# A change to a kernel

A Trainium2 kernel in raw Bass. Each change is traced through the code before it is run; then its result is given, and at the end why.

## The inputs

From the reference program:

~~~python
kernel_name = 'mk_seq_postln_d2_jaxref_r8_8b5587'
~~~

The reference program's inputs, by name, type and shape:

~~~text
L0_attn_x: float32 [16, 256, 128]
L0_attn_Wq: float32 [128, 128]
L0_attn_Wk: float32 [128, 128]
L0_attn_Wv: float32 [128, 128]
L0_attn_Eq: float32 [129, 8]
L0_attn_Ek: float32 [129, 8]
L0_attn_Ev: float32 [129, 8]
L0_ffn_Wqkv: float32 [6, 128, 3072]
L0_ffn_q_scale: float32 [6, 64]
L0_ffn_k_scale: float32 [6, 64]
L0_ffn_Wo: float32 [6, 1024, 128]
L0_ffn_ln_g: float32 [6, 128]
L0_ffn_ln_b: float32 [6, 128]
L0_ffn_W1: float32 [6, 128, 682]
L0_ffn_b1: float32 [6, 682]
L0_ffn_W2: float32 [6, 341, 128]
L0_ffn_b2: float32 [6, 128]
L1_attn_Wqkv: float32 [128, 384]
L1_attn_bqkv: float32 [384]
L1_attn_Wout: float32 [128, 128]
L1_attn_bout: float32 [128]
L1_ffn_gate_w: float32 [128, 8]
L1_ffn_w1: float32 [8, 128, 64]
L1_ffn_b1: float32 [8, 64]
L1_ffn_w2: float32 [8, 64, 128]
L1_ffn_b2: float32 [8, 128]
~~~

## The kernel

This version passes the check below. Parts that the changes do not touch are left out, as marked.

~~~python
from contextlib import ExitStack
import numpy as np
import concourse.bass as bass
from concourse import mybir
F32 = mybir.dt.float32
BF16 = mybir.dt.bfloat16
F32R = mybir.dt.float32r
ALU = mybir.AluOpType
ACT = mybir.ActivationFunctionType
AX = mybir.AxisListType
P = 128
B, S, D = 16, 256, 128
LT = S // P
NT = B * LT
H, HD = 16, 8
SCALE_A = 1.0 / HD ** 0.5
# ... lines 17 to 19 left out
LB = P // HD
NLB = P // LB
NG, GC = 4, P // 4
TABW = NREX - LB + 1
DEPTH, BH, BD, WIN = 6, 16, 64, 32
# ... lines 25 to 43 left out
    part, channel = p[:, None, None] // GC, p[:, None, None] % GC
# ... lines 45 to 51 left out
    half = np.arange(0, BD, 2, dtype=f)
# ... lines 53 to 78 left out
    at, count = {}, {}
    bank_of = {name: k % banks for k, name in enumerate(orders["loop"])}
    for part, order in orders.items():
        at[part], count[part] = {}, [0] * banks
# ... lines 83 to 87 left out
    first, loop = count["first"], count["loop"]
# ... lines 89 to 93 left out
def build_program(nc, T, out, stop=99):
    ctx = ExitStack()
    with ctx:
        def sb(stack, name, shape, dt=F32):
            return stack.enter_context(nc.sbuf_tensor(name, shape, dt))
        def sem(name):
            return ctx.enter_context(nc.semaphore(name))
# ... lines 101 to 106 left out
        gmask = sb(ctx, "gmask", [P, LB])
        ones = sb(ctx, "ones", [P, P])
        neghalf = sb(ctx, "neghalf", [P, LB])
        pause = sb(ctx, "pause", [P, 1])
        xcur = sb(ctx, "xcur", [P, LT, D])
        xT = sb(ctx, "xT", [P, S])
        psum = ctx.enter_context(nc.psum_tensor("psum", [P, 8, 512], F32))
        bank = [psum[:, i, :] for i in range(8)]
# ... lines 115 to 119 left out
        with ExitStack() as st:
# ... lines 121 to 251 left out
            x_copied, ring_full, ring_free = sem("a_x_copied"), [sem("a_ring_full0"), sem("a_ring_full1")], \
# ... lines 253 to 255 left out
            turn_full, turn_out, diag_ok, high_ok, queries_ok, values_ok = (
# ... lines 257 to 260 left out
            with nc.Block() as block:
# ... lines 262 to 279 left out
                def _(pe):
                    def sequence(part, b):
                        def room(name):
                            r, number = ring_fill(part, b, name)
                            pe.wait_ge(ring_free[r], number)
                            return ring[r], ring_full[r]
                        def out_of(name):
                            r, number = ring_fill(part, b, name)
                            pe.wait_ge(ring_free[r], number + 1)
                        def turn_x():
                            pe.wait_ge(x_copied, 1 if part == "first" else b + 2)
                            r, full = room("x")
                            for t in range(LT):
                                last = nc.tensor.transpose(r[:, t * P:(t + 1) * P], xcur[:, t, :], ident[:, :])
                            last.then_inc(full, 1)
                        def project_groups(names, rep):
                            for name in names:
                                r, full = room(name)
                                for j in range(2):
                                    last = nc.tensor.matmul(r[:, j * S:(j + 1) * S],
                                                            rep[:, 2 * name[1] + j, :, :].rearrange("p a c -> p (a c)"),
                                                            xT[:, :], start=(j == 0), stop=(j == 1), skip_group_check=True)
                                last.then_inc(full, 1)
                        def project_v():
                            r, full = room("v")
                            for t in range(LT):
                                last = nc.tensor.matmul(r[:, t * D:(t + 1) * D], xT[:, t * P:(t + 1) * P], wv[:, :],
                                                        start=(t == 0), stop=(t == 1), skip_group_check=True)
                            last.then_inc(full, 1)
                        def spread_block(name):
                            if name is None:
                                return
                            sums, parts, of = (sum_q, q_next, qs) if name[0] == "qb" else (sum_k, k_parts, ks)
# ... lines 313 to 330 left out
                        def scores(s, blocks=()):
                            lt, hq = s // 4, s % 4
# ... lines 333 to 339 left out
                            for mt in range(LT):
                                o = score[s % 2][:, mt, :].rearrange("p (h m) -> p h m", h=4)
                                hs = slice(hq * 4, hq * 4 + 4)
                                nc.tensor.matmul(o, q_parts[:, hq, lt * P:(lt + 1) * P], k_diag[:, hs, mt * P:(mt + 1) * P],
                                                 start=True, stop=False, skip_group_check=True)
                                for n in range(NLB):
                                    blk = mt * NLB + n
                                    v = lt * P - blk * LB + S - LB
                                    nc.tensor.matmul(o[:, :, n * LB:(n + 1) * LB], eq_tab[:, v:v + P],
                                                     k_blk[:, hs, blk * LB:(blk + 1) * LB], start=False, stop=False,
                                                     skip_group_check=True)
# ... lines 351 to 370 left out
                        def outputs(g):
                            pe.wait_ge(turn_out, b * 8 + 2 * g + 2)
                            lt, hh = g // 2, g % 2
                            if g == 0:
                                pe.wait_ge(values_ok, b + 1)
                            for n, name in enumerate(y(g)):
                                r, full = room(name)
                                for j in range(2):
                                    blk = lt * NLB + 2 * n + j
                                    for mt in range(LT):
                                        w = probsT[:, mt, 2 * n + j, :, :].rearrange("p h l -> p (h l)")
                                        c = hh * (1 + VW)
                                        last = nc.tensor.matmul(r[:, j * YW:(j + 1) * YW], w, values[:, mt, blk, c:c + YW],
                                                                start=(j == 0 and mt == 0), stop=(j == 1 and mt == 1),
                                                                skip_group_check=True)
# ... lines 386 to 395 left out
                        ahead = part == "loop"
# ... lines 397 to 435 left out
                def _(act):
                    def sequence(part, b):
                        def take(name):
                            r, number = ring_fill(part, b, name)
                            act.wait_ge(ring_full[r], number)
                            return ring[r], ring_free[r]
                        def turned_x():
                            r, free = take("x")
                            nc.scalar.copy(xT[:, :], r[:, 0:S]).then_inc(free, 1)
                        def high_parts(names, parts):
                            for name in names:
                                r, _ = take(name)
                                nc.scalar.copy(parts[:, 2 * name[1]:2 * name[1] + 2, :],
                                               r.rearrange("p (g s) -> p g s", g=2)).then_inc(high_ok, 1)
                        def next_queries():
                            for name in qs:
                                r, number = ring_fill(part, b, name)
                                act.wait_ge(ring_free[r], number + 1)
                            nc.scalar.copy(q_parts[:, :, :], q_next[:, :, :].bitcast(F32)).then_inc(queries_ok, 1)
                        def projected_v():
                            r, free = take("v")
                            nc.scalar.copy(v_next[:, :, :].rearrange("p t c -> p (t c)"), r[:, 0:LT * D]).then_inc(free, 1)
# ... lines 458 to 469 left out
                        def exps(s):
                            act.wait_ge(bias_ok, b * 8 + s + 1)
                            for h in range(4):
                                last = nc.scalar.activation(
                                    probs[:, s % 2, h, :].rearrange("p (t m) -> p t m", t=LT),
                                    score[s % 2][:, :, h * P:(h + 1) * P], ACT.Exp,
                                    bias=nbias[:, s % 2, h:h + 1], scale=SCALE_A)
                            last.then_inc(exp_done, 1)
# ... lines 478 to 483 left out
                        if part == "first":
                            turned_x()
                            high_parts(qs, q_next)
                            high_parts(ks, k_parts)
                            projected_v()
                            next_queries()
                            next_values()
                            return
                        ahead = part == "loop"
                        exps(0)
                        if ahead:
                            turned_x()
                        for s in range(1, 8):
                            exps(s)
                            if s == 3 and ahead:
                                projected_v()
                            if s < 7:
                                turns(s - 1)
                            if s == 1 and ahead:
# ... lines 503 to 513 stand in the diff
                        sequence("loop", b)
                    sequence("last", B - 1)
                @block.vector
                def _(dve):
                    for f in ring_free:
                        dve.sem_inc(f, 1)
                    def sequence(part, b):
                        def take(name):
                            r, number = ring_fill(part, b, name)
                            dve.wait_ge(ring_full[r], number)
                            return ring[r], ring_free[r]
                        def maxima(s):
# ... lines 526 to 530 left out
                            nc.vector.tensor_scalar(nbias[:, s % 2, :], nmax[:, s % 2, :], -SCALE_A, None,
                                                    ALU.mult).then_inc(bias_ok, 1)
                        def low_parts(names, parts, rows):
                            for name in names:
                                r, free = take(name)
                                dve.wait_ge(high_ok, (0 if part == "first" else b * 4 + 4)
                                            + (qs + ks).index(name) + 1)
                                gs = slice(2 * name[1], 2 * name[1] + 2)
                                for at in rows:
                                    last = nc.vector.tensor_tensor(parts[at, gs, :],
                                                                   r[at].rearrange("p (g s) -> p g s", g=2),
                                                                   parts[at, gs, :].bitcast(F32), ALU.subtract)
                                last.then_inc(free, 1)
                        def blocks(names, blk):
                            for name in names:
                                r, free = take(name)
                                nc.vector.tensor_tensor(
                                    blk[:, 2 * name[1]:2 * name[1] + 2, :].rearrange("p h (n l) -> p (h n) l", l=LB),
                                    r.rearrange("p (n l) -> p n l", l=LB),
                                    gmask[:, None, :].broadcast_to((P, 2 * S // LB, LB)), ALU.mult).then_inc(free, 1)
                        def relative_keys(lt):
                            for name in rk(lt):
# ... lines 553 to 555 left out
                                nc.vector.tensor_tensor(
# ... lines 557 to 559 left out
                                    ALU.add).then_inc(free, 1)
                        def outputs(g):
                            for n, name in enumerate(y(g)):
# ... lines 563 to 565 left out
                                nc.vector.tensor_tensor(ymask[:, 2 * n:2 * n + 2, :], r[:, :, 1 - hh:YW - hh],
                                                        own[:, None, hh * VW:hh * VW + 24 * HD]
                                                        .broadcast_to((P, 2, 24 * HD)), ALU.mult).then_inc(ymask_ok, 1)
# ... lines 569 to 571 left out
                            nc.vector.tensor_reduce(ysum[:, :, :], ymask[:, :, :].rearrange("p n (g d) -> p n d g", d=HD),
                                                    AX.X, ALU.add).then_inc(ysum_ok, 1)
                            dve.wait_ge(ysum_ok, b * 4 + g + 1)
                            nc.vector.tensor_tensor(yout[:, bass.ds(b * 4 + g, 1), :].rearrange("p a (n d) -> p (a n) d", d=HD),
                                                    ysum[:, :, :], rsum[:, g % 2, :, None].broadcast_to((P, 8, HD)),
                                                    ALU.mult).then_inc(yout_ok, 1)
# ... lines 578 to 584 left out
                        ahead = part == "loop"
# ... lines 586 to 620 left out
                def _(sp):
                    with sp.Fori(0, B) as b:
                        for g in range(4):
                            lt, hh = g // 2, g % 2
# ... lines 625 to 703 left out
        with ExitStack() as st:
# ... lines 705 to 722 left out
            rot, qk = sb(st, "b_rot", [P, 2, 16, BD]), sb(st, "b_qk", [P, 2, 16, BD])
# ... lines 724 to 744 left out
            x_copied, x_full, hi_done, lo_done = sem("b_x_copied"), sem("b_x_full"), sem("b_hi_done"), sem("b_lo_done")
# ... lines 746 to 821 left out
            with nc.Block() as block:
# ... lines 823 to 879 left out
                        def room(part, b, name):
                            i, number = ring_fill(part, l, b, name)
                            pe.wait_ge(ring_free[i], number)
                            return ring[i], ring_full[i]
                        def out_of(part, b, name):
                            i, number = ring_fill(part, l, b, name)
                            pe.wait_ge(ring_free[i], number + 1)
                        def turn_x(seq):
                            pe.wait_ge(x_copied, 16 * (seq + 1))
                            for t in range(LT):
                                last = nc.tensor.transpose(bank[0][:, t * P:(t + 1) * P], xcur[:, t, :], ident[:, :])
                            last.then_inc(x_full, 1)
# ... lines 892 to 1091 left out
                def _(act):
                    with act.Fori(0, DEPTH) as l:
# ... lines 1094 to 1098 left out
                        def take(part, b, name):
                            i, number = ring_fill(part, l, b, name)
                            act.wait_ge(ring_full[i], number)
                            return ring[i], ring_free[i]
# ... lines 1103 to 1137 left out
                        def exps(s, m):
                            act.wait_ge(sub_done, m)
                            if s % 2:
                                nc.scalar.activation(pp[:, :, P - WIN:P], pp0[:, :, :], ACT.Exp)
                            nc.scalar.activation(pr[:, s % 2, :, :], pr[:, s % 2, :, :], ACT.Exp).then_inc(exp_done, 1)
# ... lines 1143 to 1165 left out
                        def gates(i, q):
                            for k, c in ((0, 0), (0, 1), (2, 2)):
# ... lines 1168 to 1170 left out
                                last = nc.scalar.activation(gel[0:w, q, c, :], r, ACT.Gelu,
                                                            bias=b1[0:w, 3 + c:4 + c])
# ... lines 1173 to 1190 left out
                def _(dve):
# ... lines 1192 to 1196 left out
                    with dve.Fori(0, DEPTH) as l:
# ... lines 1198 to 1203 left out
                        def take(part, b, name):
                            i, number = ring_fill(part, l, b, name)
                            dve.wait_ge(ring_full[i], number)
                            return ring[i], ring_free[i]
# ... lines 1208 to 1256 left out
                        def residual(part, b, s, m):
                            r, free = take(part, b, ("w", s))
                            xt = X[:, bass.ds(b * 2 * LT + s // SEQ * LT + s % 2, 1), :].rearrange("p a c -> p (a c)")
                            nc.vector.tensor_tensor(xt, r[:, 0:D], xt, ALU.add).then_inc(x_attn, 1)
                            dve.wait_ge(x_attn, m + 1)
                            dve.sem_inc(free, 1)
                        def normalise(part, b, s, m):
                            for half in range(2):
                                r, free = take(part, b, (f"o{half}", s))
                                r4 = r[:, 0:4 * (BD + 1)].rearrange("p (h d) -> p h d", h=4)
                                hs = slice(4 * half, 4 * half + 4)
                                nc.vector.reciprocal(rs[:, hs], r4[:, :, BD]).then_inc(rs_done, 1)
                                dve.wait_ge(rs_done, 2 * (m - 1) + half + 1)
                                nc.vector.tensor_tensor(o[:, hs, :], r4[:, :, 0:BD],
                                                        rs[:, hs, None].broadcast_to((P, 4, BD)),
                                                        ALU.mult).then_inc(o_done, 1)
                                dve.wait_ge(o_done, 2 * (m - 1) + half + 1)
                                dve.sem_inc(free, 1)
# ... lines 1275 to 1295 left out
                        def norm_x(part, i, pair, q):
# ... lines 1297 to 1307 left out
                            nc.vector.tensor_scalar(fvar[:, q, :], mv[:, q, :, 1], EPS, None,
                                                    ALU.add).then_inc(var_done, 1)
                        def scale_x(part, i, pair, q):
# ... lines 1311 to 1313 left out
                            for t in range(LT):
                                nc.vector.tensor_scalar(xn[:, q, t, :], xs[:, t, :], mv[:, q, t, 0:1],
                                                        frstd[:, q, t:t + 1], ALU.subtract,
                                                        ALU.mult).then_inc(xn_done, 1)
                            dve.wait_ge(xn_done, n * 4 + 2 * q + 2)
                            dve.sem_inc(fr_free[q], 1)
# ... lines 1320 to 1331 left out
                        def pair_residual(part, i, q):
                            dve.wait_ge(fr_full[q], pair_fill(part, l, i, "out"))
                            xt = X[:, bass.ds(i * 2 * LT + q * LT, LT), :]
                            nc.vector.tensor_tensor(xt, fring[q][:, 0:S].rearrange("p (t c) -> p t c", t=LT), xt,
                                                    ALU.add).then_inc(x_ffn, 1)
                            dve.wait_ge(x_ffn, B + (l * NP + i) * 2 + q + 1)
                            dve.sem_inc(fr_free[q], 1)
                        def pair_slot(part, i):
                            ahead = {"first": 0, "loop": i + 1, "last": None}[part]
                            if part != "last":
                                for q in range(2):
                                    norm_x(part, i, ahead, q)
                                for q in range(2):
                                    scale_x(part, i, ahead, q)
# ... lines 1346 to 1350 left out
                        dve.wait_ge(wf_ld, (l + 1) * 16 * N_WF)
                        pair_slot("first", 0)
                        with dve.Fori(0, NP - 1) as i:
                            pair_slot("loop", i)
                        pair_slot("last", NP - 1)
        layer_norm("ln2", residual=XR)
        if stop == 2:
# ... lines 1358 to 1372 stand in the diff
            nmax = sb(st, "c_nmax", [P, 2, 4])
            rsum = sb(st, "c_rsum", [P, H])
            o = sb(st, "c_o", [P, H, HD])
            oT = sb(st, "c_oT", [P, P])
            ld = sem("c_ld")
            with nc.Block() as block:
                @block.sync
                def _(sp):
# ... lines 1381 to 1395 stand in the diff
                @block.vector
# ... lines 1397 to 1404 stand in the diff
            CSLOTS = {"first": range(-4, 0), "loop": range(NSC), "last": range(NSC)}
# ... lines 1406 to 1420 stand in the diff
                        fills.append(("w", j // 4))
                return fills
# ... lines 1423 to 1430 stand in the diff
            with nc.Block() as block:
                @block.gpsimd
                def _(pool):
                    with pool.Fori(0, B // 2) as b:
# ... lines 1435 to 1445 stand in the diff
                    def slots(part, b):
                        def room(name):
                            _, number = misc_fill(part, b, name)
                            pe.wait_ge(misc_free, number)
                            return misc
                        def out_of(name):
                            _, number = misc_fill(part, b, name)
                            pe.wait_ge(misc_free, number + 1)
                        def turn_x(q, seq):
                            pe.wait_ge(x_copied, seq + 1)
                            r = room(("x", q))
# ... lines 1457 to 1469 stand in the diff
                                last = nc.tensor.matmul(r[:, t * D:(t + 1) * D], xT[:, t * P:(t + 1) * P],
                                                        wqkv_c[:, 2 * D:3 * D], start=(t == 0), stop=(t == 1),
                                                        skip_group_check=True)
                            last.then_inc(misc_full, 1)
                        def scores(s, m):
                            q, lt, hq = s // CS, s % CS // 4, s % 4
                            if cvalid(part, s - 2):
                                pe.wait_ge(exp_done, m - 2)
# ... lines 1478 to 1488 stand in the diff
                                    mask = mask_in if mt == lt else mask_all
                                    last = nc.tensor.matmul(sc.rearrange("p (h m) -> p h m", h=4), ident80[:, :],
                                                            mask[:, None, :].broadcast_to((P, 4, P)),
                                                            start=False, stop=True, skip_group_check=True)
                            last.then_inc(score_full, 1)
                        def turn(s, m):
                            pe.wait_ge(exp_done, m)
                            if cvalid(part, s - 1):
# ... lines 1497 to 1502 left out
                        def outputs(s, m):
                            q, hq, tile = s // CS, s % 4, s // 4
                            pe.wait_ge(turn_out, m)
                            if hq == 0 and not (part == "first"):
                                pe.wait_ge(o_ok, b * 4 + tile)
                            for h in range(4):
                                hh = hq * 4 + h
                                for mt in range(LT):
                                    last = nc.tensor.matmul(o_bank[:, hh * (HD + 1):(hh + 1) * (HD + 1)],
                                                            probsT[:, s % 2, mt, h, :], vones[:, q % 2, mt, hh, :],
                                                            start=(hh == 0 and mt == 0), stop=(hh == H - 1 and mt == 1),
                                                            skip_group_check=True)
                            if hq == 3:
                                last.then_inc(o_full, 1)
                        def turn_outputs(tile):
                            pe.wait_ge(o_ok, b * 4 + tile + 1)
                            r = room(("oT", tile))
                            nc.tensor.transpose(r[:, 0:P], o[:, :, :].rearrange("p h d -> p (h d)"),
                                                ident[:, :]).then_inc(misc_full, 1)
                        def project_out(tile):
                            out_of(("oT", tile))
                            r = room(("w", tile))
                            nc.tensor.matmul(r[:, 0:D], oT[:, :], wout[:, :], start=True, stop=False)
                            nc.tensor.matmul(r[:, 0:D], ones[0:1, :], bias_o[:, :], start=False,
# ... lines 1527 to 1533 stand in the diff
                                scores(j + 4, m + 4)
                            if cvalid(part, j + 3):
                                turn(j + 3, m + 3)
# ... lines 1537 to 1547 stand in the diff
                                turn_outputs((j + 1) // 4)
                            if j % 4 == 3 and cvalid(part, j):
                                project_out(j // 4)
                    slots("first", 0)
                    with pe.Fori(0, B // 2 - 1) as b:
                        slots("loop", b)
                    slots("last", B // 2 - 1)
                @block.scalar
                def _(act):
                    def slots(part, b):
                        def take(name):
                            _, number = misc_fill(part, b, name)
                            act.wait_ge(misc_full, number)
# ... lines 1561 to 1572 stand in the diff
                                last = nc.scalar.activation(
                                    probs[:, s % 2, h, :].rearrange("p (t m) -> p t m", t=LT),
                                    score[s % 2][:, :, h * P:(h + 1) * P], ACT.Exp, bias=nmax[:, s % 2, h:h + 1])
                            last.then_inc(exp_done, 1)
                        def turns(s, m):
                            act.wait_ge(turn_full, m)
                            for mt in range(LT):
                                last = nc.scalar.copy(probsT[:, s % 2, mt, :, :],
                                                      turned[mt].rearrange("p (h l) -> p h l", h=4))
# ... lines 1582 to 1600 stand in the diff
                    slots("last", B // 2 - 1)
                @block.vector
                def _(dve):
                    dve.sem_inc(misc_free, 1)
                    def slots(part, b):
                        def take(name):
                            _, number = misc_fill(part, b, name)
                            dve.wait_ge(misc_full, number)
                        def maxima(s, m):
                            dve.wait_ge(score_full, m)
# ... lines 1611 to 1616 stand in the diff
                                                    misc[:, 0:LT * D].rearrange("p (t h d) -> p t h d", t=LT, h=H),
                                                    bias_v[:, :].rearrange("p (h d) -> p h d", h=H)[:, None, :, :]
                                                    .broadcast_to((P, LT, H, HD)), ALU.add).then_inc(misc_free, 1)
                        def normalise(tile):
                            n = b * 4 + tile + 1
                            dve.wait_ge(o_full, n)
                            r3 = o_bank[:, 0:H * (HD + 1)].rearrange("p (h d) -> p h d", h=H)
                            nc.vector.reciprocal(rsum[:, :], r3[:, :, 0]).then_inc(rsum_ok, 1)
                            dve.wait_ge(rsum_ok, n)
                            nc.vector.tensor_tensor(o[:, :, :], r3[:, :, 1:HD + 1],
                                                    rsum[:, :, None].broadcast_to((P, H, HD)),
                                                    ALU.mult).then_inc(o_ok, 1)
                        def turned_outputs(tile):
                            take(("oT", tile))
                            nc.vector.tensor_copy(oT[:, :], misc[:, 0:P]).then_inc(misc_free, 1)
                        def residual(tile):
# ... lines 1633 to 1646 stand in the diff
                                turned_outputs((j + 1) // 4)
                            if j % 4 == 3 and cvalid(part, j):
                                residual(j // 4)
                    slots("first", 0)
                    with dve.Fori(0, B // 2 - 1) as b:
                        slots("loop", b)
                    slots("last", B // 2 - 1)
# ... lines 1654 to 1656 left out
        with ExitStack() as st:
# ... lines 1658 to 1660 left out
            w2 = sb(st, "d_w2", [P, NPR, D])
            b2 = sb(st, "d_b2", [NEXP, D])
# ... lines 1663 to 1673 left out
            ld = sem("d_ld")
            x_copied, xT_full, xT_ok, lg_full, ct_full, ct_ok = (
                sem(f"d_{n}") for n in ("x_copied", "xT_full", "xT_ok", "lg_full", "ct_full", "ct_ok"))
# ... lines 1677 to 1679 left out
            with nc.Block() as block:
                @block.sync
                def _(sp):
                    sp.dma_start(gate_w[:, :], T["L1_ffn_gate_w"]).then_inc(ld, 16)
                    sp.dma_start(lower[:, :, :].rearrange("p a c -> p (a c)"), T["lower"]).then_inc(ld, 16)
                    sp.dma_start(w1[:, :, :], T["L1_ffn_w1"].rearrange("e d h -> d e h")).then_inc(ld, 16)
                    sp.dma_start(b1[:, :], T["L1_ffn_b1"].rearrange("(a e) h -> (e h) a", e=2),
                                 allow_slow_non_contiguous=True).then_inc(ld, 16)
                    sp.dma_start(w2[:, :, :], T["L1_ffn_w2"].rearrange("(a e) h d -> (e h) a d", e=2)).then_inc(ld, 16)
                    sp.dma_start(b2[:, :], T["L1_ffn_b2"]).then_inc(ld, 16)
                    sp.dma_start(rows[:, :, :].rearrange("p a c -> p (a c)"), T["expert_rows"]).then_inc(ld, 16)
                    sp.wait_ge(ld, 16 * 7)
            xT_b, lg_b, ct_b = bank[0], bank[1], bank[2]
            with nc.Block() as block:
                @block.gpsimd
                def _(pool):
                    with pool.Fori(0, B) as b:
                        nc.gpsimd.tensor_copy(xcur[:, :, :], X[:, bass.ds(b * LT, LT), :]).then_inc(x_copied, 1)
                        pool.wait_ge(xT_full, b + 1)
                @block.tensor
                def _(pe):
                    with pe.Fori(0, B) as b:
                        pe.wait_ge(x_copied, b + 1)
# ... lines 1703 to 1715 left out
                def _(act):
                    with act.Fori(0, B) as b:
                        act.wait_ge(xT_full, b + 1)
                        nc.scalar.copy(xT[:, :], xT_b[:, 0:S])
                        nc.scalar.copy(xT_all[:, bass.ds(b * S, S)], xT_b[:, 0:S]).then_inc(xT_ok, 1)
                        for t in range(LT):
                            act.wait_ge(max_ok, b * LT + t + 1)
                            nc.scalar.activation(gexp[:, :], lg_b[:, t * NEXP:(t + 1) * NEXP], ACT.Exp,
                                                 bias=gmax[:, 0:1], accum_out=gsum[:, 0:1]).then_inc(exp_ok, 1)
                        act.wait_ge(ct_full, b + 1)
                        nc.scalar.copy(coefT_all[:, bass.ds(b * S, S)], ct_b[0:NEXP, 0:S]).then_inc(ct_ok, 1)
                @block.vector
                def _(dve):
                    with dve.Fori(0, B) as b:
                        dve.wait_ge(lg_full, b + 1)
                        for t in range(LT):
# ... lines 1732 to 1737 left out
                            nc.vector.tensor_scalar(gate[:, :], gexp[:, :], grec[:, 0:1], None, ALU.mult).then_inc(gate_ok, 1)
# ... lines 1739 to 1744 left out
                            nc.vector.tensor_tensor(equal[:, :, :], equal[:, :, :], lower[:, :, :], ALU.mult).then_inc(cmp_ok, 1)
# ... lines 1746 to 1760 left out
            with nc.Block() as block:
# ... lines 1762 to 1767 left out
                def _(pe):
                    with pe.Fori(0, B) as b:
                        for a in range(NPR):
                            last = nc.tensor.matmul(h_b[:, a // 2, (a % 2) * S:(a % 2) * S + S],
                                                    w1[:, 2 * a:2 * a + 2, :].rearrange("p e h -> p (e h)"),
                                                    xT_all[:, bass.ds(b * S, S)], start=(a % 2 == 0), stop=(a % 2 == 1),
                                                    skip_group_check=True)
                        last.then_inc(h_full, 1)
                        pe.wait_ge(c_copied, b + 1)
                        for a in range(NPR):
                            last = nc.tensor.matmul(cb_b[:, a // 2, (a % 2) * S:(a % 2) * S + S], rows[:, a, :],
                                                    coefT[:, :], start=(a % 2 == 0), stop=(a % 2 == 1),
                                                    skip_group_check=True)
# ... lines 1781 to 1834 left out
~~~

## The check

Each version is built for the chip and then run in the instruction-level simulator with its race detector on. The run must end, and the outputs must be finite and agree with the reference within bounds. A version can fail by a data race, a semaphore race, a deadlock, NaN or inf, wrong values, a read of memory that it has not written, or a refusal by the build. The simulator fills memory that was never written with NaN and refuses most reads of bytes that still belong to an earlier tile.

## Change 1, to the kernel above

~~~diff
--- before.py
+++ after.py
@@ -503,11 +503,10 @@
                                 high_parts(qs, q_next)
                             if s == 2 and ahead:
                                 high_parts(ks, k_parts)
-                        if ahead:
-                            next_queries()
                         turns(6)
                         turns(7)
                         if ahead:
+                            next_queries()
                             next_values()
                     sequence("first", 0)
                     with act.Fori(0, B - 1) as b:
@@ -1358,15 +1357,16 @@
             return store_stream("stop")
         with ExitStack() as st:
             wqkv_c = sb(st, "c_wqkv", [P, 3 * D])
-            bias_q, bias_k = sb(st, "c_bias_q", [P, 1]), sb(st, "c_bias_k", [P, 1])
+            wq_rep, wk_rep = (sb(st, n, [P, NG, 4, GC]) for n in ("c_wq_rep", "c_wk_rep"))
+            bias_q, bias_k = sb(st, "c_bias_q", [P, NG]), sb(st, "c_bias_k", [P, NG])
+            head_rows = sb(st, "c_head_rows", [P, 4])
             bias_v, bias_o = sb(st, "c_bias_v", [P, D]), sb(st, "c_bias_o", [1, D])
             wout = sb(st, "c_wout", [P, D])
-            kmask = sb(st, "c_kmask", [P, H])
             mask0 = sb(st, "c_mask0", [P, P])
             mask_in, mask_all = sb(st, "c_mask_in", [P, P], BF16), sb(st, "c_mask_all", [P, P], BF16)
             ident80 = sb(st, "c_ident80", [P, P], BF16)
-            qT, kT = sb(st, "c_qT", [P, 2, S]), sb(st, "c_kT", [P, S])
-            k_diag = sb(st, "c_k_diag", [P, 2, H, S])
+            q_parts, k_parts = sb(st, "c_q_parts", [P, 2, NG, S], F32R), sb(st, "c_k_parts", [P, NG, S], F32R)
+            k_diag = sb(st, "c_k_diag", [P, 2, H, S], F32R)
             vones = sb(st, "c_vones", [P, 2, LT, H, HD + 1])
             probs = sb(st, "c_probs", [P, 2, 4, S])
             probsT = sb(st, "c_probsT", [P, 2, LT, 4, P])
@@ -1381,15 +1381,17 @@
                     bq = T["L1_attn_bqkv"]
                     sp.dma_start(wqkv_c[:, :], T["L1_attn_Wqkv"]).then_inc(ld, 16)
                     sp.dma_start(wout[:, :], T["L1_attn_Wout"]).then_inc(ld, 16)
-                    sp.dma_start(bias_q[:, :], bq[0:D].rearrange("(p a) -> p a", a=1),
-                                 allow_slow_non_contiguous=True).then_inc(ld, 16)
-                    sp.dma_start(bias_k[:, :], bq[D:2 * D].rearrange("(p a) -> p a", a=1),
-                                 allow_slow_non_contiguous=True).then_inc(ld, 16)
+                    for t, bias in ((0, bias_q), (1, bias_k)):
+                        for copy in range(4):
+                            sp.dma_start(bias[copy * GC:(copy + 1) * GC, :],
+                                         bq[t * D:(t + 1) * D].rearrange("(g c) -> c g", g=NG),
+                                         allow_slow_non_contiguous=True).then_inc(ld, 16)
+                    sp.dma_start(head_rows[:, :], T["head_rows"]).then_inc(ld, 16)
                     sp.dma_start(bias_v[:, :],
                                  bq[2 * D:3 * D].rearrange("(a p) -> a p", a=1).broadcast_to((P, D))).then_inc(ld, 16)
                     sp.dma_start(bias_o[:, :], T["L1_attn_bout"].rearrange("(a p) -> a p", a=1)).then_inc(ld, 16)
                     sp.dma_start(mask0[:, :], T["causal"]).then_inc(ld, 16)
-                    sp.wait_ge(ld, 16 * 7)
+                    sp.wait_ge(ld, 16 * 14)
                 @block.gpsimd
                 def _(pool):
                     nc.gpsimd.memset(vones[:, :, :, :, :], 1.0)
@@ -1397,8 +1399,12 @@
                 def _(dve):
                     nc.vector.memset(mask_all[:, :], -125.0)
                     nc.vector.tensor_scalar(ident80[:, :], ident[:, :], 80.0, None, ALU.mult)
-                    nc.vector.tensor_scalar(kmask[:, :], gmask[:, :], SCALE_A, None, ALU.mult)
-                    dve.wait_ge(ld, 16 * 7)
+                    dve.wait_ge(ld, 16 * 14)
+                    for t, rep in ((0, wq_rep), (1, wk_rep)):
+                        w = wqkv_c[:, t * D:(t + 1) * D].rearrange("p (g c) -> p g c", g=NG)[:, :, None, :]
+                        nc.vector.tensor_scalar(rep[:, :, :, :], w.broadcast_to((P, NG, 4, GC)),
+                                                1.0 if t == 0 else SCALE_A, None, ALU.mult)
+                    nc.vector.tensor_scalar(bias_k[:, :], bias_k[:, :], SCALE_A, None, ALU.mult)
                     nc.vector.tensor_copy(mask_in[:, :], mask0[:, :])
             CS = 4 * LT
             NSC = 2 * CS
@@ -1406,15 +1412,17 @@
             def cvalid(part, step):
                 return {"first": step >= 0, "loop": True, "last": step < NSC}[part]
             def prepares(part, s):
-                what = {4: "x", 5: "qk", 0: "v"}.get(s % CS)
-                q = s // CS + (what != "v")
-                return (what, q) if what and cvalid(part, s) and cvalid(part, q * CS) and (part != "first" or q == 0) else None
+                what = {2: "x", 3: "k0", 4: "k1", 5: "q0", 6: "q1", 0: "v"}.get(s % CS)
+                q = s // CS + (what != "v") + (2 if part == "first" else 0)
+                return (what, q) if what and cvalid(part, s) and cvalid(part, q * CS) else None
+            def sequence_of(part, b, q):
+                return q - 2 if part == "first" else b * 2 + q
             def misc_fills(part):
-                fills = [("x", 2), ("qk", 2)] if part == "first" else []
+                fills = [(what, 2) for what in ("x", "k0", "k1", "q0", "q1")] if part == "first" else []
                 for j in CSLOTS[part]:
                     if prepares(part, j + 4):
                         what, q = prepares(part, j + 4)
-                        fills.append((what, 2 if part == "first" else q))
+                        fills.append((what, q))
                     if (j + 1) % 4 == 3 and cvalid(part, j + 1):
                         fills.append(("oT", (j + 1) // 4))
                     if j % 4 == 3 and cvalid(part, j):
@@ -1423,8 +1431,8 @@
             misc_fill, _ = ring_plan({part: misc_fills(part) for part in CSLOTS}, 1)
             o_bank, misc = bank[0], bank[1]
             score, turned = [psum[:, 2:4, :], psum[:, 4:6, :]], bank[6:8]
-            x_copied, misc_full, misc_free, k_ok, diag_ok = (sem("c_x_copied"), sem("c_misc_full"), sem("c_misc_free"),
-                                                             sem("c_k_ok"), sem("c_diag_ok"))
+            x_copied, misc_full, misc_free, high_ok, k_ok, diag_ok = (
+                sem(f"c_{n}") for n in ("x_copied", "misc_full", "misc_free", "high_ok", "k_ok", "diag_ok"))
             score_full, max_ok, exp_done = sem("c_score_full"), sem("c_max_ok"), sem("c_exp_done")
             turn_full, turn_out, o_full = sem("c_turn_full"), sem("c_turn_out"), sem("c_o_full")
             rsum_ok, o_ok = sem("c_rsum_ok"), sem("c_o_ok")
@@ -1435,11 +1443,11 @@
                         for q in range(2):
                             nc.gpsimd.tensor_copy(xcur[:, :, :],
                                                   X[:, bass.ds(b * 2 * LT + q * LT, LT), :]).then_inc(x_copied, 1)
-                            for hq in range(4):
-                                pool.wait_ge(k_ok, b * 2 + q + 1)
-                                hs = slice(hq * 4, hq * 4 + 4)
-                                nc.gpsimd.tensor_tensor(k_diag[:, q, hs, :], kT[:, None, :].broadcast_to((P, 4, S)),
-                                                        kmask[:, hs, None].broadcast_to((P, 4, S)),
+                            for hq in range(NG):
+                                pool.wait_ge(k_ok, (b * 2 + q) * 2 + hq // 2 + 1)
+                                nc.gpsimd.tensor_tensor(k_diag[:, q, hq * 4:hq * 4 + 4, :],
+                                                        k_parts[:, hq:hq + 1, :].bitcast(F32).broadcast_to((P, 4, S)),
+                                                        head_rows[:, :, None].broadcast_to((P, 4, S)),
                                                         ALU.mult).then_inc(diag_ok, 1)
                 @block.tensor
                 def _(pe):
@@ -1457,13 +1465,16 @@
                             for t in range(LT):
                                 last = nc.tensor.transpose(r[:, t * P:(t + 1) * P], xcur[:, t, :], ident[:, :])
                             last.then_inc(misc_full, 1)
-                        def project_qk(q):
-                            out_of(("x", q))
-                            r = room(("qk", q))
-                            nc.tensor.matmul(r[:, 0:S], wqkv_c[:, 0:D], xT[:, :], start=True, stop=False,
-                                             skip_group_check=True)
-                            nc.tensor.matmul(r[:, S:2 * S], wqkv_c[:, D:2 * D], xT[:, :], start=False, stop=True,
-                                             skip_group_check=True).then_inc(misc_full, 1)
+                        def project_groups(what, q):
+                            if what == "k0":
+                                out_of(("x", q))
+                            rep, g = {"q": wq_rep, "k": wk_rep}[what[0]], 2 * int(what[1])
+                            r = room((what, q))
+                            for j in range(2):
+                                last = nc.tensor.matmul(r[:, j * S:(j + 1) * S],
+                                                        rep[:, g + j, :, :].rearrange("p a c -> p (a c)"), xT[:, :],
+                                                        start=(j == 0), stop=(j == 1), skip_group_check=True)
+                            last.then_inc(misc_full, 1)
                         def project_v(q):
                             r = room(("v", q))
                             for t in range(LT):
@@ -1478,11 +1489,11 @@
                             if lt == 0:
                                 pe.wait_ge(diag_ok, (b * 2 + q) * 4 + hq + 1)
                                 if hq == 0:
-                                    out_of(("qk", 2 if part == "first" else q))
+                                    out_of(("q1", 2 if part == "first" else q))
                             for mt in range(LT):
                                 sc = score[s % 2][:, mt, :]
                                 last = nc.tensor.matmul(sc.rearrange("p (h m) -> p h m", h=4),
-                                                        qT[:, q % 2, lt * P:(lt + 1) * P],
+                                                        q_parts[:, q % 2, hq, lt * P:(lt + 1) * P],
                                                         k_diag[:, q % 2, hq * 4:hq * 4 + 4, mt * P:(mt + 1) * P],
                                                         start=True, stop=(mt < lt), skip_group_check=True)
                                 if mt >= lt:
@@ -1527,7 +1538,8 @@
                                              stop=True).then_inc(misc_full, 1)
                         if part == "first":
                             turn_x(2, 0)
-                            project_qk(2)
+                            for what in ("k0", "k1", "q0", "q1"):
+                                project_groups(what, 2)
                         for j in CSLOTS[part]:
                             m = b * NSC + j + 1
                             if cvalid(part, j + 4):
@@ -1537,11 +1549,11 @@
                             if prepares(part, j + 4):
                                 what, q = prepares(part, j + 4)
                                 if what == "x":
-                                    turn_x(q, b * 2 + q)
-                                elif what == "qk":
-                                    project_qk(q)
+                                    turn_x(q, sequence_of(part, b, q))
+                                elif what != "v":
+                                    project_groups(what, q)
                                 else:
-                                    project_v(2 if part == "first" else q)
+                                    project_v(q)
                             if cvalid(part, j + 2):
                                 outputs(j + 2, m + 2)
                             if (j + 1) % 4 == 3 and cvalid(part, j + 1):
@@ -1561,12 +1573,14 @@
                         def turned_x(q):
                             take(("x", q))
                             nc.scalar.copy(xT[:, :], misc[:, 0:S]).then_inc(misc_free, 1)
-                        def projected_qk(q):
-                            take(("qk", q))
-                            nc.scalar.activation(kT[:, :], misc[:, S:2 * S], ACT.Identity,
-                                                 bias=bias_k[:, 0:1]).then_inc(k_ok, 1)
-                            nc.scalar.activation(qT[:, q % 2, :], misc[:, 0:S], ACT.Identity,
-                                                 bias=bias_q[:, 0:1]).then_inc(misc_free, 1)
+                        def high_parts(what, q):
+                            take((what, q))
+                            parts = k_parts if what[0] == "k" else q_parts[:, q % 2, :, :]
+                            bias = bias_k if what[0] == "k" else bias_q
+                            for j in range(2):
+                                g = 2 * int(what[1]) + j
+                                nc.scalar.activation(parts[:, g, :], misc[:, j * S:(j + 1) * S], ACT.Identity,
+                                                     bias=bias[:, g:g + 1]).then_inc(high_ok, 1)
                         def exps(s, m):
                             act.wait_ge(max_ok, m)
                             for h in range(4):
@@ -1582,19 +1596,20 @@
                             last.then_inc(turn_out, 1)
                         if part == "first":
                             turned_x(2)
-                            projected_qk(2)
+                            for what in ("k0", "k1", "q0", "q1"):
+                                high_parts(what, 2)
                         for j in CSLOTS[part]:
                             m = b * NSC + j + 1
                             if cvalid(part, j + 3):
                                 turns(j + 3, m + 3)
-                            if cvalid(part, j + 4):
-                                exps(j + 4, m + 4)
                             if prepares(part, j + 4):
                                 what, q = prepares(part, j + 4)
                                 if what == "x":
                                     turned_x(q)
-                                elif what == "qk":
-                                    projected_qk(q)
+                                elif what != "v":
+                                    high_parts(what, q)
+                            if cvalid(part, j + 4):
+                                exps(j + 4, m + 4)
                     slots("first", 0)
                     with act.Fori(0, B // 2 - 1) as b:
                         slots("loop", b)
@@ -1611,6 +1626,21 @@
                             nc.vector.tensor_reduce(nmax[:, s % 2, :],
                                                     score[s % 2].rearrange("p t (h m) -> p h t m", h=4),
                                                     AX.XY, ALU.max, negate=True).then_inc(max_ok, 1)
+                        def low_parts(what, q):
+                            take((what, q))
+                            half, of_k = int(what[1]), what[0] == "k"
+                            parts, bias = (k_parts, bias_k) if of_k else (q_parts[:, q % 2, :, :], bias_q)
+                            n = sequence_of(part, b, q) * 8 + (0 if of_k else 4) + 2 * half
+                            for j in range(2):
+                                g = 2 * half + j
+                                dve.wait_ge(high_ok, n + j + 1)
+                                for at in ([slice(GC, 2 * GC), slice(3 * GC, P)] if of_k else [slice(2 * GC, P)]):
+                                    last = nc.vector.scalar_tensor_tensor(
+                                        parts[at, g, :], misc[at, j * S:(j + 1) * S], bias[at, g:g + 1],
+                                        parts[at, g, :].bitcast(F32), ALU.add, ALU.subtract)
+                            last.then_inc(misc_free, 1)
+                            if of_k:
+                                nc.vector.memset(pause[:, :], 0.0).then_inc(k_ok, 1)
                         def projected_v(q):
                             take(("v", q))
                             nc.vector.tensor_tensor(vones[:, q % 2, :, :, 1:HD + 1],
@@ -1633,14 +1663,19 @@
                             take(("w", tile))
                             xt = X[:, bass.ds(b * 2 * LT + tile, 1), :].rearrange("p a c -> p (a c)")
                             nc.vector.tensor_tensor(xt, misc[:, 0:D], xt, ALU.add).then_inc(misc_free, 1)
+                        if part == "first":
+                            for what in ("k0", "k1", "q0", "q1"):
+                                low_parts(what, 2)
                         for j in CSLOTS[part]:
                             m = b * NSC + j + 1
                             if cvalid(part, j + 4):
                                 maxima(j + 4, m + 4)
                             if prepares(part, j + 4):
                                 what, q = prepares(part, j + 4)
-                                if what == "v":
-                                    projected_v(2 if part == "first" else q)
+                                if what[0] in "kq":
+                                    low_parts(what, q)
+                                elif what == "v":
+                                    projected_v(q)
                             if (j + 2) % 4 == 3 and cvalid(part, j + 2):
                                 normalise((j + 2) // 4)
                             if (j + 1) % 4 == 3 and cvalid(part, j + 1):
~~~

### Trace

1. The diff, in order.
- Phase a, ACT: `next_queries()` moves behind `turns(6)` and `turns(7)`.
- Phase c buffers: adds `wq_rep`, `wk_rep`, `head_rows`, `q_parts`, `k_parts`; widens the biases to [P, 4]; drops `kmask`, `qT`, `kT`; makes `k_diag` F32R.
- Loads: eight bias DMAs plus `head_rows`; `ld` limit 16*14.
- DVE setup: builds the reps and scales `bias_k`.
- Planning: `prepares`, `sequence_of`, `misc_fills`; semaphore `high_ok`.
- Pool: `k_diag` from `k_parts` and `head_rows`, two `k_ok` counts per sequence.
- PE: `project_groups` into bank 1 (`misc`); scores read `q_parts`.
- ACT: `high_parts`, placed before `exps`.
- DVE: `low_parts`, `pause` memset.

2. Can the moved `next_queries` hang or overwrite live data? It takes no ring slot: it waits `ring_free` and writes `q_parts` with `queries_ok`. It stays after `exps(7)`, so old queries are not overwritten earlier than before. `q_next` is written next by the following sequence's `high_parts`, later on the same ACT queue. After `next_values`, ACT's next need is `exps(0)` of the following sequence. PE's loop order is left out, so whether a wait on `queries_ok` precedes `turn(7)` cannot be read; no printed line shows such a cycle.

3. Space: 2 × 2,048 B for the reps, 8,192 B for `q_parts`, 4,096 B for `k_parts`, less about 3 KiB dropped, roughly 13 KiB more. The full total cannot be formed. Printed phase c buffers are tens of KiB per partition.

4. Load count: wqkv, wout, 2*4 biases, head_rows, bias_v, bias_o, mask0 = 14. Both waits say 16*14. Each bias slice is [32, 4] on both sides, and four copies fill partitions 0-127. The builder of `head_rows` is not printed. DVE reads the loaded buffers only after its wait, and the next Block follows.

5. Scale and layout. `rep[:, g, a, c]` holds column 32g+c, repeated for a=0..3, so a projection yields four copies of 32 channels. `wk_rep` and `bias_k` both carry `SCALE_A`, replacing `kmask`. Low rows are 64-127 for q; 32-63 and 96-127 for k. The four blocks give high·high, high·low, low·high and low·low, whose sum is the full product. Both score operands are F32R.

6. Do the fills line up? In first, s=0..3 gives v 2, nothing, x 3, k0 3, after the prologue x, k0, k1, q0, q1 with q=2. In loop, s=4..19 gives k1 1, q0 1, q1 1, v 1, x 2, k0 2, k1 2, q0 2, q1 2, v 2, x 3, k0 3. The next trip resumes at k1 1, the same sequence. In last, s=10 fails `cvalid(16)`, so only k1 1, q0 1, q1 1 and v 1 remain. Every `out_of` name is in its own part: `("x", 3)` in first and loop, `("q1", 1)` at j=2 before scores(8) at j=4.

7. Semaphore values. `sequence_of` gives 0 and 1 in first; loop b=0 gives 1, 2, 3; b=6 ends at 15; last gives 15. ACT raises `high_ok` by 8 per sequence in order k0, k1, q0, q1, against DVE offsets 0, 2, 4, 6 plus j+1. `k_ok` rises by 2; pool waits base+1, +1, +2, +2. Each fill gets one `misc_free` from ACT (x) or DVE (others), with one fill outstanding at a time.

8. Does a cycle arise from preparing before `exps`? At trip j, PE issues scores(j+4), turn(j+3), then the fill. turn(j+3) needs exps(j+3) from the previous ACT trip. DVE runs maxima(j+4), then waits for `high_ok`, which ACT raises after turns(j+3) without needing exps(j+4). oT and w fills are freed by DVE at their own trip. The x of sequence 1 at j=-2 needs pool's diagonals for sequence 0, whose `k_ok` comes in DVE's prologue. No cycle.

9. Is single `k_parts` overwritten early? Pool's diagonals for n precede its xcur copy for n+1; `turn_x` waits for that copy, then x, k0 and ACT's write follow. The copy's completion covers all cores, each serving its partitions in order, so this closes. `k_diag` and `q_parts` alternate by sequence parity, and scores of n-2 precede the projections of n on PE.

10. Does `k_ok` cover the low writes? It hangs on `nc.vector.memset(pause[:, :], 0.0)`, behind the subtracts on DVE. The Trainium skill says the next Vector op ordinarily waits for the pipe to empty, but warns that this is not a visibility fence for a same-engine read. Here the reader is pool, waiting on a later instruction's completion; `exps` likewise signals several ACT writes from the last. PE's q side waits `misc_free`, raised by the last subtract itself.

11. `vones` after the reorder: v at j=4 is written by DVE before maxima(9) at j=5; turn(9), before outputs(8) at j=6, waits `exp_done` for that. This closes for the first trip too.

12. `low_parts` legality: `scalar_tensor_tensor` takes one PSUM tensor, an SBUF pointer scalar and an SBUF tensor, all in the same starting quadrant; ACT's bias is a [P, 1] column.

13. Bank 1 sharing: `dve.wait_ge(high_ok, n + j + 1)` lets DVE read `misc[at, 0:S]` after ACT's j=0 activation, while ACT may still read `misc[:, S:2 * S]`. Both are reads, of disjoint columns, so no data order is violated. The Trainium skill says ScalarE and VectorE reads of one bank and quadrant collide on silicon, reads included. Phase a avoided that by one `high_ok` for the whole copy. Whether the simulator's detector reports read against read is not shown; this stays open. PE's next write is ordered behind both readers, since DVE waited for the second `high_ok`.

14. Weighing: counts, fills, layouts, buffer reuse and operand rules close. The riskiest access is the overlapping read of bank 1; as data it closes by the `high_ok` waits and `last.then_inc(misc_free, 1)`. A bank conflict there is the leading alternative, timing-dependent and between reads only. The forecast is a pass, with that reservation.

Verdict before the run: it passes the check (chance of passing: 62 in 100).

### Result

The version failed with a data race.

~~~text
PsumBankConflict: PSUM bank conflict (core 0): DVE READ(psum) and the earlier Activation READ(psum) both use PSUM bank 1, partitions 32-63, and nothing orders them: the earlier instruction is Activation instruction #5390 and engine DVE is only synchronized with Activation instructions through #5389.
Prior Instruction I-7653 : ACT Activation out=[dt.float32r@c_k_parts_set+256:[[1024, 128], [1, 256]]] in=[dt.float32@psum_set+768:[[4096, 128], [1, 256]], dt.float32@c_bias_k_set+1:[[4, 128], [1, 1]], 1, 0] func=ActivationFunctionType.Identity  update:S[c_high_ok]++1
Current Instruction I-8031 : DVE TensorScalarPtr wait:S[c_high_ok]>=1 out=[dt.float32r@c_k_parts_set+32768:[[1024, 32], [1, 256]]] in=[dt.float32@psum_set+131584:[[4096, 32], [1, 256]], dt.float32@c_bias_k_set+128:[[4, 32], [1, 1]], dt.float32@c_k_parts_set+32768:[[1024, 32], [1, 256]]] op0=AluOpType.add reverse0=False op1=AluOpType.subtract reverse1=False apply_transpose=False is_tensor_scalar_addr=False is_scalar_tensor_tensor=True is_tensor_tensor_scan=False negate_second_output=False 
~~~

## Trying a fix

Step 13 found it. Activation #5390 is `high_parts` with j=1, reading `psum` +768; the DVE read at 131584 (partition 32, column 512) is `low_parts` with j=0, whose wait of 1 covers only #5389. DVE must wait for both `high_ok` counts before its first read.

~~~diff
--- before.py
+++ after.py
@@ -1632,7 +1632,7 @@
                             parts, bias = (k_parts, bias_k) if of_k else (q_parts[:, q % 2, :, :], bias_q)
                             n = sequence_of(part, b, q) * 8 + (0 if of_k else 4) + 2 * half
+                            dve.wait_ge(high_ok, n + 2)
                             for j in range(2):
                                 g = 2 * half + j
-                                dve.wait_ge(high_ok, n + j + 1)
                                 for at in ([slice(GC, 2 * GC), slice(3 * GC, P)] if of_k else [slice(2 * GC, P)]):
                                     last = nc.vector.scalar_tensor_tensor(
~~~

Both ACT reads of a fill now precede either DVE subtract, and the next fill cannot start before `misc_free` from the last subtract, so bank 1 has one reader at a time. ACT raises both counts without waiting for DVE between them, so no cycle appears; the values n+2 match eight counts per sequence. The remaining risk is a later fault hidden by this stop, such as the `k_ok` hand-over to pool or the final numbers. Chance of passing: 85 in 100.

The patched version failed with a data race.

~~~text
RaceCondition: Single-core race (core 0)
WRITE(pause) without proper synchronization with prior op WRITE(pause) which is DVE instruction #8399, but this WRITE is only synchronized with DVE instructions through #8398.
Prior Instruction I-8035 : DVE Memset out=[dt.float32@pause_set:[[1, 128], [1, 1]]] mode=Const constant=0  update:S[c_k_ok]++1
Current Instruction I-8042 : DVE Memset out=[dt.float32@pause_set:[[1, 128], [1, 1]]] mode=Const constant=0  update:S[c_k_ok]++1
~~~

### A second try, on top of the first

The first fault is gone: no bank conflict is reported, and a race that its stop had hidden now shows. Both memsets are DVE's own write of `pause` in `low_parts`. I-8035 is instruction #8399, most likely for k0, and I-8042 the next one, for k1. The k0 subtract before the memset raises `misc_free`; PE then projects k1, and DVE's `take` learns through that chain of #8398 only. Nothing waits for `k_ok`, which #8399 raises. The change added this memset line without a wait on it; step 10 considered only pool's side. Queue order is no completion here, so DVE must wait for its own count: two per sequence, plus `half`, plus one. Waiting right behind the memset covers every repetition and follows `normalise`, which waits for `rsum_ok`.

~~~diff
--- before.py
+++ after.py
@@ -1642,4 +1642,5 @@
                             if of_k:
                                 nc.vector.memset(pause[:, :], 0.0).then_inc(k_ok, 1)
+                                dve.wait_ge(k_ok, sequence_of(part, b, q) * 2 + half + 1)
                         def projected_v(q):
                             take(("v", q))
~~~

Each memset of `pause` now follows a wait for the one before it, and the counts 1, 2, 3 and so on agree with pool's waits for `k_ok`. The wait depends only on DVE's own earlier instruction, so it closes no cycle. Later `k_ok` counts are still ordered behind those that pool counted. What remains is a race further into the loop, or the accuracy of the split products. Chance of passing: 82 in 100.

The patched version passed the check.

The run confirms both waits together, on the simulator and not on a chip. They cure the faults by real order, but DVE's first subtract can no longer overlap ACT's second activation, and DVE waits out each `pause` memset. One sentence of the second cause is false: "Nothing waits for `k_ok`". Pool does, by `pool.wait_ge(k_ok, ...)`; what lacked was a wait on DVE. No further place to mend shows in the printed lines.

## Why change 1 failed

The rule is the Trainium skill's, on its page "PSUM — Partial Sum Buffer": two engines may not use one bank and quadrant at once, reads and disjoint columns included. Before the change, the only two readers of a `qk` fill in bank 1 were ACT's own activations, and DVE read nothing of it.

The second fault is a write after a write on one engine. The check counts an earlier DVE instruction as finished only where a wait, direct or through other engines, or an explicit drain shows it; queue order alone does not. Both memsets write 0.0 and no printed line reads `pause`, so this race alone shows no wrong value. The second wait is therefore not shown to change any result; it gives the order that the check asks for.

On a chip the first fault can go wrong if the accesses overlap: the skill page measured ScalarE and VectorE reads at disjoint columns raising `PSUM_COLLISION`, mostly with wrong read data. This kernel was not run on a chip.

The trace in hindsight. Step 13 found the exact pair and quoted `dve.wait_ge(high_ok, n + j + 1)`, and it was true that nothing printed before the run showed whether the detector reports read against read. Its fault was to leave the pair open, although the skill page that it cites includes reads against reads and disjoint columns. It had also named what protects phase a: one `high_ok` for the whole copy.

Step 14 then treated the risk as closed "as data" and called it timing-dependent, though a detector of missing order needs no actual overlap.

Step 10 asked whether the `pause` memset covers the subtracts for pool, and the patched version passed with that hand-over in place. It did not ask what orders one memset of `pause` behind the one before it, and the run after the first try failed there. Step 14's statement that buffer reuse closes is false for `pause`.

To carry over. When one pass over a PSUM bank is split into several instructions with an increment each, check whether the other engine's first wait lets it into that bank and quadrant before the last of them has finished; reads of disjoint columns still conflict. For this check, a scratch write on DVE added only to carry an increment needs a wait, direct or through other engines, or an explicit drain, that orders it behind DVE's previous write of the same bytes.
